# A change to a kernel

A Trainium2 kernel in raw Bass. Each change is traced through the code before it is run; then its result is given, and at the end why.

## The inputs

The reference program's inputs, by name, type and shape:

~~~text
x: float32 [1250, 1024]
src: int32 [21250]
dst: int32 [21250]
edge_type_8: int32 [21250]
L0_gnn_weight: float32 [8, 1024, 1024]
L0_gnn_root: float32 [1024, 1024]
L0_gnn_bias: float32 [1024]
L0_gnn_w_gate: float32 [2048, 1024]
L0_gnn_b_gate: float32 [1024]
L0_ffn_gate_w: float32 [8, 1024]
L0_ffn_w1: float32 [8, 1024, 256]
L0_ffn_w2: float32 [8, 256, 1024]
L0_ffn_w3: float32 [8, 1024, 256]
~~~

## The kernel

This version passes the check below. Parts that the changes do not touch are left out, as marked.

~~~python
import numpy as np
import concourse.bass as bass
from concourse import mybir
from contextlib import ExitStack
F32 = mybir.dt.float32
F32R = mybir.dt.float32r
BF16 = mybir.dt.bfloat16
I32 = mybir.dt.int32
U32 = mybir.dt.uint32
ALU = mybir.AluOpType
ACT = mybir.ActivationFunctionType
AX = mybir.AxisListType
P = 128
BANK = 512
EPS = 1e-5
GROUP = 2
def shapes(x, src, weight, w1, gate_w):
    s = {}
    s["N"], s["D"] = x.shape
    s["E"] = src.shape[0]
    s["R"] = weight.shape[0]
    s["X"], _, s["H"] = w1.shape
    s["NT"] = -(-s["N"] // P)
    s["NP"] = s["NT"] * P
    s["KC"] = s["D"] // P
    s["HC"] = s["H"] // P
    s["EFULL"] = s["E"] // P
    s["EREST"] = s["E"] - s["EFULL"] * P
    s["ECOLS"] = 168
    pad = GROUP * P
    groups = (s["E"] + s["NT"] * (pad - 1)) // pad
    s["ET"] = -(-groups // 2) * 2 * GROUP
    s["MT"] = (2 * s["N"] + s["X"] * (P - 1)) // P
    s["MTE"] = s["MT"] + s["MT"] % 2
    return s
def build_program(nc, x, src, dst, edge_type, weight, root, bias, w_gate, b_gate,
                  gate_w, w1, w2, w3, out):
    s = shapes(x, src, weight, w1, gate_w)
    N, D, R, X, H, NT, NP, KC, HC = (s[k] for k in ("N", "D", "R", "X", "H", "NT", "NP", "KC", "HC"))
    E, EFULL, EREST, ECOLS, ET, MT, MTE = (
# ... lines 41 to 51 stand in the diff
        class Zone:
            def __init__(self, start, length):
                self.at, self.end, self.start = start, start + length, start
            def put(self, name, shape, dt):
                n = size[dt] * int(np.prod(shape[1:]))
                n = -(-n // 32) * 32
                assert self.at + n <= self.end, (name, self.at + n - self.end)
                t = nc.alloc_sbuf_tensor_at(name, shape, dt, offset=self.at)
                self.at += n
                return t
        KB = 1024
        base = -(-nc.sbuf_base // 32) * 32
        LIMIT = nc.sbuf_base + nc.sbuf_bytes_remaining
        keep = Zone(base, 13 * KB // 2)
        OFF_T = base + 13 * KB // 2
        OFF_STAGE = OFF_T + 80 * KB
        OFF_YOUT = OFF_STAGE + 8 * KB
        OFF_W0 = OFF_YOUT + 8 * KB
        OFF_W1 = OFF_W0 + 32 * KB
        OFF_END = OFF_W1 + 32 * KB
        ident = keep.put("ident", [P, P], F32)
        iota = keep.put("iota", [P, 257], F32)
        lanes = keep.put("lanes", [P, 1], F32)
        mean = keep.put("mean", [P, NT], F32)
        rstd = keep.put("rstd", [P, NT], F32)
        edge_row = keep.put("edge_row", [P, ET], I32)
        edge_dst = keep.put("edge_dst", [P, ET], F32)
        edge_key = keep.put("edge_key", [P, ET], I32)
        edge_w = keep.put("edge_w", [P, ET], F32)
        tile_block = keep.put("tile_block", [P, ET], I32)
        tri = keep.put("tri", [P, P], BF16)
        ones = keep.put("ones", [P, P], BF16)
        acc = nc.alloc_sbuf_tensor_at("acc", [P, NT * D], F32, offset=OFF_END)
        def dram(name, shape, dt=F32):
            return nc.dram_tensor(name, shape, dt, kind="Internal").ap()
        Y = dram("Y", (R * NP, D))
        YX = dram("YX", (2, NP, D))
        INV = dram("INV", (KEYS, 1))
# ... lines 90 to 104 left out
        place_lo = z2.put("place_lo", [P, ECOLS], F32)
        place_hi = z2.put("place_hi", [P, ECOLS], F32)
        val_src = z2.put("val_src", [P, ECOLS], F32)
        val_dst = z2.put("val_dst", [P, ECOLS], F32)
        key_hi = z2.put("key_hi", [P, ECOLS], F32)
        key_lo = z2.put("key_lo", [P, ECOLS], F32)
        blk_base = z2.put("blk_base", [P, NT], F32)
        z2t = Zone(z2.at, LIMIT - z2.at)
        onehot = z2t.put("onehot", [P, NT, ECOLS], BF16)
        before = z2t.put("before", [P, NT, ECOLS], F32)
        within = z2t.put("within", [P, 3 * ECOLS], F32)
        ones_f = z2t.put("ones_f", [P, ECOLS], F32)
        edge_tmp = z2t.put("edge_tmp", [P, ECOLS], I32)
        dlo = z2t.put("dlo", [P, ECOLS], F32)
        blk = z2t.put("blk", [P, ECOLS], F32)
        typ = z2t.put("typ", [P, ECOLS], F32)
        posf = z2t.put("posf", [P, ECOLS], F32)
        src_i = z2t.put("src_i", [P, ECOLS], I32)
        dst_i = z2t.put("dst_i", [P, ECOLS], I32)
        typ_i = z2t.put("typ_i", [P, ECOLS], I32)
# ... lines 125 to 129 left out
        stat = z2t.put("stat", [P, NT, 2, 6], F32)
        aggr = z2t.put("aggr", [P, NT, 2], F32)
        tmp10 = z2t.put("tmp10", [P, 4, NT], F32)
        def x_tile(j):
            return x_first[:, j] if j < XA else x_last[:, j - XA]
        LN_GROUPS = ((0, 1), (1, 2), (2, 3), (3, 4), (4, 6), (6, 8), (8, NT))
        xin = [sem(f"x_loaded{j}") for j in range(NT)]
        edges_set, edges_in = sem("edges_set"), sem("edges_in")
        consts = sem("consts_ready")
        onehot_ready, totals_done, totals_read, tri_done, tri_read = (
            sem("block_onehot_ready"), sem("column_totals_done"), sem("column_totals_read"),
            sem("ranks_done"), sem("ranks_read"))
        pad_set = sem("pad_rows_set")
        norm_ready, tr_done, hi_done, lo_done = (
            sem("norm_ready"), sem("transposed"), sem("xhi_written"), sem("xlo_written"))
        var_ready, sqrt_ready = sem("var_ready"), sem("sqrt_ready")
        groups = [list(range(a, min(a + 3, NT))) for a in range(0, NT, 3)]
        stage = nc.alloc_sbuf_tensor_at("w_stage", [P, 2, 2, HALF], F32, offset=OFF_STAGE)
        w_early = nc.alloc_sbuf_tensor_at("w_early", [P, 2, 2, HALF], F32, offset=OFF_YOUT)
        yout = nc.alloc_sbuf_tensor_at("y_out", [P, 4, HALF], F32, offset=OFF_YOUT)
        whi = [nc.alloc_sbuf_tensor_at(f"whi{h}", [P, KC, HALF], F32R, offset=o)
               for h, o in enumerate((OFF_W0, OFF_W1))]
        wlo = [nc.alloc_sbuf_tensor_at(f"wlo{h}", [P, KC, HALF], F32R, offset=o + 16 * KB)
               for h, o in enumerate((OFF_W0, OFF_W1))]
        z2b = Zone(z2.at, LIMIT - z2.at)
        CPQ = 7
        SORT_R = ECOLS // (8 * CPQ)
        assert SORT_R * 8 * CPQ == ECOLS
        oh_lo = z2b.put("oh_lo", [P, CPQ, P], F32R)
        oh_val = z2b.put("oh_val", [P, CPQ, 2, ET], F32R)
        oh_khi = z2b.put("oh_khi", [P, CPQ, KHI], BF16)
        oh_klo = z2b.put("oh_klo", [P, CPQ, 256], BF16)
        placed = z2b.put("placed", [P, 2, ET], F32)
        placed_i = z2b.put("placed_i", [P, 3, ET], I32)
        tfl = z2b.put("tfl", [P, 4, ET], F32)
        inv = z2b.put("inv", [KHI, 256], F32)
        YB, PLACE_BANK, COUNT_BANK = 4, psum[6], psum[7]
        w_in = [sem(f"w_stage_loaded{i}") for i in range(2)]
        early_in = [sem(f"w_early_loaded{i}") for i in range(2)]
        def staged(r, h, q):
            if isinstance(r, int) and (r, h) == (0, 0):
                return (stage[:, q], w_in[q], 16) if q < 2 else (w_early[:, q - 2], early_in[q - 2], 16)
            return stage[:, q % 2], w_in[q % 2], 16 * (r * 4 + h * 2 + q // 2)
        w_hi, w_lo = sem("w_hi_written"), sem("w_lo_written")
# ... lines 174 to 181 stand in the diff
            return w[2 * q * P:(2 * q + 2) * P, h * HALF:(h + 1) * HALF].rearrange("(k p) n -> p k n", p=P)
        with nc.Block() as block:
            @block.sync
            def _(sp):
                def load(r, h, q, first=False):
                    n = r * 8 + h * 4 + q
                    if not first:
                        sp.wait_ge(w_lo, n - 1)
                    w = (weight[bass.ds(r, 1)].rearrange("a k n -> (a k) n") if not isinstance(r, int)
                         else root if r == R else weight[r])
                    place, arrived, _ = staged(r, h, q)
                    sp.dma_start(place, w_rows(w, q, h)).then_inc(arrived, 16)
                def store(r, h, j):
                    m = r * 2 * NT + h * NT + j
                    sp.wait_ge(y_evac, m + 1)
                    sp.dma_start(Y[bass.ds(r * NP + j * P, P), h * HALF:(h + 1) * HALF],
                                 yout[:, (h * NT + j) % YB]).then_inc(y_out[(h * NT + j) % YB], 16)
                def load_x(*tiles):
                    for j in tiles:
                        if j == NT - 1:
                            sp.wait_ge(pad_set, 1)
                        sp.dma_start(x_tile(j)[:rows(j)], x[j * P:j * P + rows(j), :]).then_inc(xin[j], 16)
                load_x(0)
# ... lines 205 to 226 left out
                with sp.Fori(1, R - 1) as r:
                    relation(r)
                relation(R - 1, last=True)
                for i in range(YB):
                    sp.wait_ge(y_out[i], 16 * (R * 2 * NT // YB))
            @block.scalar
            def _(act):
# ... lines 234 to 281 left out
                with act.Fori(1, R - 1) as r:
                    relation(r)
                relation(R - 1)
            @block.vector
            def _(dve):
# ... lines 287 to 291 left out
                def columns(r, part, first=False):
                    if not first:
                        dve.wait_ge(cols_used, (r - 1) * 8 + part)
                    for i in range(CPQ):
                        c = (r - 1) * 8 * CPQ + part * CPQ + i
                        at = bass.ds(c, 1)
                        v.tensor_scalar(oh_lo[:, i], iota[:, 0:P], place_lo[:, at], None, ALU.is_equal)
                        v.tensor_scalar(oh_val[:, i, 0], iota[:, 0:ET], place_hi[:, at], val_src[:, at],
                                        ALU.is_equal, ALU.mult)
                        v.tensor_scalar(oh_val[:, i, 1], iota[:, 0:ET], place_hi[:, at], val_dst[:, at],
                                        ALU.is_equal, ALU.mult)
                        v.tensor_scalar(oh_khi[:, i], iota[:, 0:KHI], key_hi[:, at], None, ALU.is_equal)
                        ins = v.tensor_scalar(oh_klo[:, i], iota[:, 0:256], key_lo[:, at], None, ALU.is_equal)
                    ins.then_inc(cols_ready, 1)
                def edge_places():
# ... lines 307 to 313 left out
                    for j in range(NT):
                        ins = v.tensor_scalar(onehot[:, j, :], blk[:], float(j), None, ALU.is_equal)
# ... lines 316 to 318 left out
                    step(v.tensor_scalar(dlo[:], dlo[:], 1.0, float(R), ALU.add, ALU.mult))
                    step(v.tensor_tensor(val_dst[:], dlo[:], typ[:], ALU.add))
# ... lines 321 to 324 left out
                    step(v.scalar_tensor_tensor(key_lo[:], dlo[:], float(R), typ[:], ALU.mult, ALU.add))
                    for g, js in enumerate(groups):
                        dve.wait_ge(totals_done, g + 1)
                        for n, j in enumerate(js):
                            step(v.tensor_tensor_scan(before[:, j, :], ones_f[:], psum[4 + g][:, n * ECOLS:(n + 1) * ECOLS],
                                                      0.0, ALU.mult, ALU.add))
                            step(v.tensor_copy(cnt_f[:, 0, j:j + 1], before[:, j, ECOLS - 1:ECOLS]))
                            ins = v.tensor_tensor(before[:, j, :], before[:, j, :],
                                                  psum[4 + g][:, n * ECOLS:(n + 1) * ECOLS], ALU.subtract)
                            step(ins)
                    shift = (GROUP * P).bit_length() - 1
                    step(v.tensor_scalar(cnt_i[:, 0, :], cnt_f[:, 0, :], float(GROUP * P - 1), None, ALU.add))
# ... lines 337 to 339 left out
                    step(v.tensor_tensor_scan(cnt_f[:, 2, :], ones_f[:, 0:NT], cnt_f[:, 1, :], 0.0, ALU.mult, ALU.add))
# ... lines 341 to 343 left out
                    for g, js in enumerate(groups):
                        dve.wait_ge(tri_done, g + 1)
                        w = len(js) * ECOLS
                        step(v.tensor_tensor(within[:, :w], psum[4 + g][:, :w],
                                             before[:, js[0]:js[-1] + 1, :].rearrange("p j c -> p (j c)"), ALU.add))
                        for n, j in enumerate(js):
                            cut = within[:, n * ECOLS:(n + 1) * ECOLS]
                            step(v.scalar_tensor_tensor(cut, cut, blk_base[:, j:j + 1], onehot[:, j, :],
                                                        ALU.add, ALU.mult))
                            step(v.tensor_tensor(posf[:], posf[:], cut, ALU.add))
# ... lines 354 to 365 left out
                def normalize(g):
                    a, b = LN_GROUPS[g]
                    for j in range(a, b):
                        dve.wait_ge(xin[j], 16)
                        v.bn_stats(stat[:, j, 0, :], x_tile(j)[:, 0:HALF])
                        step1(v.bn_stats(stat[:, j, 1, :], x_tile(j)[:, HALF:D]))
                        step1(v.bn_aggr(aggr[:, j, :], stat[:, j, :, :].rearrange("p a b -> p (a b)")))
                    v.tensor_scalar(tmp10[:, 0, a:b], aggr[:, a:b, 1], EPS, None, ALU.add).then_inc(var_ready, 1)
# ... lines 374 to 379 left out
                    step1(v.tensor_scalar(tmp10[:, 3, a:b], tmp10[:, 3, a:b], -0.5, 1.5, ALU.mult, ALU.add))
# ... lines 381 to 422 left out
                step(v.tensor_copy(placed[:], PLACE_BANK[:, 0:2 * ET].rearrange("p (a t) -> p a t", a=2)))
                step(v.tensor_scalar(inv[:], COUNT_BANK[0:KHI, 0:256], 1.0, None, ALU.max))
                v.reciprocal(inv[:], inv[:]).then_inc(inv_ready, 1)
                step(v.tensor_copy(placed_i[:, 0], placed[:, 1]))
                step(v.tensor_scalar(placed_i[:, 1], placed_i[:, 0], 3, None, ALU.arith_shift_right))
                step(v.tensor_copy(edge_dst[:], placed_i[:, 1]))
                step(v.tensor_scalar(placed_i[:, 2], placed_i[:, 0], R - 1, None, ALU.bitwise_and))
                step(v.tensor_copy(tfl[:, 0], placed_i[:, 2]))
                step(v.scalar_tensor_tensor(edge_row[:], tfl[:, 0], float(NP), placed[:, 0], ALU.mult, ALU.add))
                step(v.tensor_scalar(tfl[:, 1], iota[:, 0:ET], float(P), None, ALU.mult))
                step(v.memset(tfl[:, 2], 0.0))
                for j in range(1, NT):
                    step(v.scalar_tensor_tensor(tfl[:, 2], tfl[:, 1], blk_base[:, j:j + 1], tfl[:, 2],
                                                ALU.is_ge, ALU.add))
                step(v.tensor_copy(tile_block[:], tfl[:, 2]))
                step(v.scalar_tensor_tensor(tfl[:, 3], tfl[:, 2], float(P * R), placed[:, 1], ALU.mult, ALU.add))
                v.tensor_scalar(edge_key[:], tfl[:, 3], -float(R), 0.0, ALU.add, ALU.max).then_inc(key_ready, 1)
                with dve.Fori(1 + SORT_R, R - 1) as r:
                    relation(r, False)
                relation(R - 1, False)
            @block.gpsimd
            def _(pool):
                built = sem("built")
                nc.gpsimd.memset(ident[:], 0.0).then_inc(built, 1)
                nc.gpsimd.memset(tri[:], 1.0).then_inc(built, 1)
                pool.wait_ge(built, 2)
                nc.gpsimd.affine_select(out=ident[:], in_=ident[:], compare_op=ALU.not_equal, fill=1.0,
                                        base=0, pattern=[[-1, P]], channel_multiplier=1).then_inc(consts, 1)
                nc.gpsimd.affine_select(out=tri[:], in_=tri[:], compare_op=ALU.is_gt, fill=0.0,
                                        base=0, pattern=[[1, P]], channel_multiplier=-1).then_inc(consts, 1)
                nc.gpsimd.memset(ones[:], 1.0).then_inc(consts, 1)
                nc.gpsimd.iota(iota[:], pattern=[[1, 257]], base=0, channel_multiplier=0,
                               allow_small_or_imprecise_dtypes=True).then_inc(consts, 1)
                nc.gpsimd.iota(lanes[:], pattern=[[1, 1]], base=0, channel_multiplier=1,
                               allow_small_or_imprecise_dtypes=True).then_inc(consts, 1)
                pool.wait_ge(edges_set, 1)
                for tile, vec in ((src_i, src), (dst_i, dst), (typ_i, edge_type)):
                    pool.dma_start(tile[:, 0:EFULL], vec[0:EFULL * P].rearrange("(p c) -> p c", p=P)
                                   ).then_inc(edges_in, 16)
                    pool.dma_start(tile[0:EREST, EFULL:EFULL + 1],
                                   vec[EFULL * P:E].rearrange("(p c) -> p c", c=1)).then_inc(edges_in, 16)
                pool.wait_ge(inv_ready, 1)
# ... lines 465 to 477 stand in the diff
                def product(r, h, j, first=False):
                    m = r * 2 * NT + h * NT + j
                    slot = (h * NT + j) % YB
                    if first and h == 0:
                        pe.wait_ge(lo_done, 2 * (j + 1))
                    if not (first and h * NT + j < YB):
                        pe.wait_ge(y_evac, m + 1 - YB)
                    at = slice(j * P, (j + 1) * P)
                    for k in range(KC):
                        if j == 0 and k % 2 == 0:
                            pe.wait_ge(w_lo, r * 8 + h * 4 + k // 2 + 1)
                        pe.matmul(psum[slot][:], xhi[:, k, at], whi[h][:, k], start=(k == 0), stop=False)
                        pe.matmul(psum[slot][:], xhi[:, k, at], wlo[h][:, k], start=False, stop=False)
                        ins = pe.matmul(psum[slot][:], xlo[:, k, at], whi[h][:, k], start=False, stop=(k == KC - 1))
                    ins.then_inc(y_ready, 1)
                def columns(r, part, first=False, last=False):
                    pe.wait_ge(cols_ready, (r - 1) * 8 + part + 1)
                    for i in range(CPQ):
                        a, z = first and i == 0, last and i == CPQ - 1
                        pe.matmul(PLACE_BANK[:, 0:2 * ET], oh_lo[:, i],
                                  oh_val[:, i].rearrange("p a t -> p (a t)"), start=a, stop=z, skip_group_check=True)
                        ins = pe.matmul(COUNT_BANK[0:KHI, 0:256], oh_khi[:, i], oh_klo[:, i],
                                        start=a, stop=z, skip_group_check=True)
                    ins.then_inc(cols_used, 1)
                def ranks(left, done):
                    pe.wait_ge(onehot_ready, 1)
                    for g, js in enumerate(groups):
                        pe.matmul(psum[4 + g][:, :len(js) * ECOLS], left[:],
# ... lines 506 to 516 left out
                        ins.then_inc(tr_done, 1)
                pe.wait_ge(consts, 5)
                turn(0)
                turn(1)
                def relation(r, sorts, start=False, first=False, last=False):
                    for h in range(2):
                        for j in range(NT):
                            product(r, h, j, start)
                            if start and h == 0 and j + 2 < NT:
                                turn(j + 2)
                            if start and (h, j) == RANK_AFTER[0]:
                                ranks(ones, totals_done)
                            if start and (h, j) == RANK_AFTER[1]:
                                pe.wait_ge(totals_read, 1)
                                ranks(tri, tri_done)
                            if sorts and j % 2 == 1 and j < 8:
                                part = 4 * h + j // 2
                                columns(r, part, first and part == 0, last and part == 7)
                relation(0, False, start=True)
                relation(1, True, first=True)
                with pe.Fori(2, SORT_R) as r:
                    relation(r, True)
                relation(SORT_R, True, last=True)
                with pe.Fori(1 + SORT_R, R) as r:
# ... lines 541 to 547 stand in the diff
        sel = Zone(OFF_YOUT + 4 * KB, 4 * KB).put("sel", [P, SR, P], F32R)
        LAG_SPLIT, LAG_OUT = 3, 4
        w_in = [sem(f"w3_stage_loaded{i}") for i in range(2)]
        w_hi, w_lo, w_free = sem("w3_hi_written"), sem("w3_lo_written"), sem("w3_half_used")
        y_ready, y_evac = sem("y3_ready"), sem("y3_evacuated")
        y_out = [sem(f"y3_stored{i}") for i in range(2)]
        g_in = [sem(f"rows_gathered{i}") for i in range(GR)]
        sel_ready, g_hi, g_lo, g_used, acc_done = (
            sem("sel_ready"), sem("rows_hi"), sem("rows_lo"), sem("edge_tiles_used"), sem("pairs_accumulated"))
        def steps():
            half, t, later = NT * KC, 0, {}
            for c in range(4 * half):
                g, j, k = c // half, c % half // KC, c % KC
                yield "product", g, c % half
                if (c + 1 - KC) * ET // (4 * half - KC) > t:
                    yield "edges", t
                    t += 1
                if j == NT - 1 and k % 2 == 1 and g < 3:
                    later.setdefault(c + LAG_SPLIT, []).append(("split", g + 1, k // 2))
                if k == KC - 1:
                    later.setdefault(c + LAG_OUT, []).append(("evacuate", g, j))
                yield from later.pop(c, [])
            for c in sorted(later):
                yield from later[c]
        with nc.Block() as block:
            @block.sync
            def _(sp):
                def load(g, q):
                    n = 4 * (g - 1) + q
                    if n >= 2:
                        sp.wait_ge(w_lo, n - 1)
                    w = root if g < 2 else w_gate[D:2 * D, :]
                    sp.dma_start(stage[:, q % 2], w_rows(w, q, g % 2)).then_inc(w_in[q % 2], 16)
                for g in range(4):
                    for j in range(NT):
                        if j == 2 and g == 0:
                            load(1, 0)
                            load(1, 1)
                        if j == 2 and g == 3:
                            sp.wait_ge(w_lo, 12)
                            for q in (0, 1):
                                sp.dma_start(stage[:, q], w_rows(w_gate, q, 0)).then_inc(w_in[q], 16)
                        if j == NT - 1 and g < 3:
                            load(g + 1, 2)
                            load(g + 1, 3)
                        sp.wait_ge(y_evac, g * NT + j + 1)
                        sp.dma_start(YX[g // 2, j * P:(j + 1) * P, (g % 2) * HALF:(g % 2 + 1) * HALF],
                                     yout[:, j % 2]).then_inc(y_out[j % 2], 16)
                    if g < 2:
                        load(g + 2, 0)
                        load(g + 2, 1)
                for i in range(2):
# ... lines 600 to 617 stand in the diff
                    act.wait_ge(w_in[q % 2], 16 * (2 * (g - 1) + q // 2 + 1))
                    if q < 3:
                        act.wait_ge(w_free, 3 * (g - 1) + q + 1)
                    else:
# ... lines 622 to 628 stand in the diff
                                         scale=edge_w[:, t:t + 1]).then_inc(g_hi, 1)
                def evacuate(g, j):
                    act.wait_ge(y_ready, g * NT + j + 1)
                    if g * NT + j >= 2:
                        act.wait_ge(y_out[j % 2], 16 * (g * (NT // 2) + j // 2))
                    nc.scalar.activation(yout[:, j % 2], psum[j % 2][:], ACT.Copy).then_inc(y_evac, 1)
                for what, *n in steps():
                    if what == "edges":
                        edges_hi(*n)
                    elif what == "split":
                        split_hi(*n)
                    elif what == "evacuate":
                        evacuate(*n)
            @block.vector
            def _(dve):
                v = nc.vector
                def split_lo(g, q):
# ... lines 646 to 651 stand in the diff
                                           ghi[:, t % HR].bitcast(F32), ALU.mult, ALU.subtract).then_inc(g_lo, 1)
                def accumulate(n):
                    block_of = dve.value_load(tile_block[0:1, n * GROUP:n * GROUP + 1], min_val=0, max_val=NT - 1)
# ... lines 655 to 670 stand in the diff
                    accumulate(n)
            @block.tensor
            def _(pe):
                def product(g, j, k):
                    if k == 0 and g * NT + j >= 2:
                        pe.wait_ge(y_evac, g * NT + j - 1)
                    if g and j == 0 and k % 2 == 0:
                        pe.wait_ge(w_lo, 4 * (g - 1) + k // 2 + 1)
                    at = slice(j * P, (j + 1) * P)
                    pe.matmul(psum[j % 2][:], xhi[:, k, at], whi[0][:, k], start=(k == 0), stop=False)
                    pe.matmul(psum[j % 2][:], xhi[:, k, at], wlo[0][:, k], start=False, stop=False)
                    ins = pe.matmul(psum[j % 2][:], xlo[:, k, at], whi[0][:, k], start=False, stop=(k == KC - 1))
                    if k == KC - 1:
                        ins.then_inc(y_ready, 1)
                    elif j == NT - 1 and k % 2 == 1:
                        ins.then_inc(w_free, 1)
                def edges(t):
# ... lines 688 to 694 stand in the diff
                        bank = psum[2 + 2 * (n % 3) + c]
                        cols = slice(c * BANK, (c + 1) * BANK)
                        pe.matmul(bank[:], sel[:, t % SR], ghi[:, t % HR, cols], start=start, stop=False)
                        ins = pe.matmul(bank[:], sel[:, t % SR], glo[:, t % GR, cols], start=False, stop=stop)
                    ins.then_inc(g_used, 1)
                for what, *n in steps():
                    if what == "product":
                        product(n[0], n[1] // KC, n[1] % KC)
                    elif what == "edges":
                        edges(*n)
        wghi = nc.alloc_sbuf_tensor_at("wghi", [P, KC, D], F32R, offset=OFF_T)
        wglo = nc.alloc_sbuf_tensor_at("wglo", [P, KC, D], F32R, offset=OFF_T + 32 * KB)
        za, zb, zc = (Zone(OFF_T + 64 * KB, 16 * KB), Zone(OFF_YOUT, OFF_W1 - OFF_YOUT),
                      Zone(OFF_W1, OFF_END - OFF_W1))
        zd = Zone(after_acc, LIMIT - after_acc)
        uhi = za.put("uhi", [P, 2, D], F32R)
        ulo = za.put("ulo", [P, 2, D], F32R)
        u = zb.put("u", [P, 2, D], F32)
        xr = zb.put("xr", [P, 2, D], F32)
        zg = zb.put("zg", [P, 2, D], F32)
        th = zb.put("th", [P, 2, D], F32)
        xn = zb.put("xn", [P, 2, D], F32)
        x1 = zc.put("x1", [P, 2, D], F32)
# ... lines 718 to 721 left out
        gw_t = zd.put("gw_t", [P, KC, X], F32)
# ... lines 723 to 727 left out
        wg_early = [nc.alloc_sbuf_tensor_at(f"wg_early{i}", [P, 2, HALF], F32, offset=zc.start + 4 * KB * i)
# ... lines 729 to 746 left out
        with nc.Block() as block:
            @block.sync
            def _(sp):
# ... lines 750 to 767 left out
                sp.dma_start(gw_rows[0:X, :], gate_w).then_inc(small_in, 16)
# ... lines 769 to 794 left out
            def _(pool):
                pool.wait_ge(rows_in, 16)
                for j in range(NT):
# ... lines 798 to 802 left out
                    nc.gpsimd.tensor_tensor(zg[:, i], zg[:, i], bgate_b[:], ALU.add).then_inc(bg_done, 1)
                    nc.gpsimd.tensor_tensor(xr[:, i], xr[:, i], xn[:, i], ALU.add).then_inc(sum_done, 1)
            @block.scalar
            def _(act):
                def split_hi(n):
# ... lines 808 to 810 left out
                    nc.scalar.activation(wghi[:, 2 * q:2 * q + 2, h * HALF:(h + 1) * HALF], place,
                                         ACT.Copy).then_inc(w_hi, 1)
                def u_part(j):
                    for g in range(2):
# ... lines 815 to 817 left out
                        nc.scalar.activation(uhi[:, j % 2, g * BANK:(g + 1) * BANK], psum[g][:],
# ... lines 819 to 837 left out
                nc.scalar.activation(gw_t[:], psum[7][:, 0:KC * X].rearrange("p (k e) -> p k e", e=X),
# ... lines 839 to 847 left out
            def _(dve):
                v = nc.vector
                step = chain(dve)
                def split_lo(n):
                    h, q = n // 4, n % 4
                    dve.wait_ge(w_hi, n + 1)
                    at = (slice(None), slice(2 * q, 2 * q + 2), slice(h * HALF, (h + 1) * HALF))
                    v.tensor_tensor(wglo[at], wg_staged(n)[0], wghi[at].bitcast(F32), ALU.subtract).then_inc(w_lo, 1)
                def make_u(j):
                    dve.wait_ge(r_in[j % 2], 16 * (j // 2 + 1))
                    v.tensor_tensor(u[:, j % 2], u[:, j % 2], acc[:, j * D:(j + 1) * D], ALU.add).then_inc(u_done, 1)
                def u_low(j):
                    for g in range(2):
                        dve.wait_ge(uhi_done, 2 * j + g + 1)
                        at = (slice(None), j % 2, slice(g * BANK, (g + 1) * BANK))
# ... lines 863 to 868 left out
                def finish(j):
                    i = j % 2
                    dve.wait_ge(bg_done, j + 1)
                    for c in range(2):
                        dve.wait_ge(z_done, 2 * j + c + 1)
                        ins = v.tensor_tensor(zg[:, i, c * BANK:(c + 1) * BANK], psum[2 + 2 * i + c][:],
                                              zg[:, i, c * BANK:(c + 1) * BANK], ALU.add)
# ... lines 876 to 884 left out
                    v.tensor_tensor(x1[:, i], xr[:, i], th[:, i], ALU.add).then_inc(x1_done, 1)
                    dve.wait_ge(x1_done, j + 1)
                    v.bn_stats(st2[:, 0, :], x1[:, i, 0:HALF])
                    step(v.bn_stats(st2[:, 1, :], x1[:, i, HALF:D]))
                    step(v.bn_aggr(ag2[:], st2[:].rearrange("p a b -> p (a b)")))
                    v.tensor_scalar(rs[:, 0:1], ag2[:, 1:2], EPS, -0.5, ALU.add, ALU.mult)
                    step(v.tensor_scalar(rs[:, 1:2], ag2[:, 1:2], EPS, None, ALU.add))
                    step(v.tensor_scalar(rs_i[:, 0:1], rs[:, 1:2].bitcast(I32), 1, None, ALU.arith_shift_right))
                    step(v.tensor_scalar(rs_i[:, 1:2], rs_i[:, 0:1], -1.0, float(0x5F3759DF), ALU.mult, ALU.add))
                    y = rs_i[:, 1:2].bitcast(F32)
                    for n in range(3):
                        step(v.scalar_tensor_tensor(rs[:, 2:3], y, rs[:, 0:1], y, ALU.mult, ALU.mult))
                        step(v.scalar_tensor_tensor(rs[:, 3:4], rs[:, 2:3], 1.5, y, ALU.add, ALU.mult))
# ... lines 898 to 920 left out
            def _(pe):
# ... lines 922 to 935 left out
                def gate(j, c):
# ... lines 937 to 940 left out
                    for k in range(KC):
                        if j == 0 and k % 2 == 0:
                            pe.wait_ge(w_lo, 4 * c + k // 2 + 1)
                        at, cols = slice(k * P, (k + 1) * P), slice(c * BANK, (c + 1) * BANK)
                        bank = psum[2 + 2 * i + c]
                        pe.matmul(bank[:], uhi[:, i, at], wghi[:, k, cols], start=(k == 0), stop=False)
                        pe.matmul(bank[:], uhi[:, i, at], wglo[:, k, cols], start=False, stop=False)
                        ins = pe.matmul(bank[:], ulo[:, i, at], wghi[:, k, cols], start=False, stop=(k == KC - 1))
                    ins.then_inc(z_done, 1)
                def logits(j):
                    pe.wait_ge(tx_evac, 2 * (j + 1))
                    pe.wait_ge(gwt_evac, 1)
                    for k in range(KC):
                        ins = pe.matmul(LOGITS[:, j * X:(j + 1) * X], xn2t[:, k], gw_t[:, k],
# ... lines 955 to 958 left out
                for k in range(KC):
                    ins = pe.transpose(psum[7][:, k * X:(k + 1) * X], gw_rows[0:X, k * P:(k + 1) * P], ident[0:X, 0:X])
# ... lines 961 to 975 left out
        lg = z5.put("lg", [P, NT, X], F32)
        pr = z5.put("pr", [P, NT, X], F32)
# ... lines 978 to 982 left out
        oh_e = z5.put("oh_e", [P, X, C2], BF16)
        bef = z5.put("bef", [P, X, C2], F32)
        wit = z5.put("wit", [P, X, C2], F32)
        ce = z5.put("ce", [P, 4, X], F32)
        ce_i = z5.put("ce_i", [P, 2, X], I32)
# ... lines 988 to 1005 left out
        first_tile = z5.put("first_tile", [P, X], I32)
# ... lines 1007 to 1017 left out
        GX = 4
# ... lines 1019 to 1026 left out
        assert 16 * C2 * MTE <= 24 * KB
# ... lines 1028 to 1046 left out
        assert HC == 2 and 2 * H == BANK
        score_ready, out_stored = sem("scores_placed"), sem("out_stored")
        with nc.Block() as block:
            @block.sync
            def _(sp):
                for e in range(X):
# ... lines 1053 to 1067 left out
            def _(pool):
                nc.gpsimd.iota(tok_f[:], pattern=[[P, NT]], base=1, channel_multiplier=1,
                               allow_small_or_imprecise_dtypes=True).then_inc(rt_iota, 1)
                pool.wait_ge(rt_idx, 1)
                def gather(i):
                    if i >= GX:
                        pool.wait_ge(xt_done, 2 * (i - GX + 1))
                    nc.gpsimd.indirect_dma_start(
                        out=xg[:, i % GX], out_offset=None, in_=XN2,
                        in_offset=bass.IndirectOffsetOnAxis(ap=tok_i[:, i:i + 1], axis=0)).then_inc(xg_in[i % GX], 16)
# ... lines 1078 to 1087 left out
                def add_out(i):
# ... lines 1089 to 1092 left out
                    nc.gpsimd.indirect_dma_start(
                        out=X1, out_offset=bass.IndirectOffsetOnAxis(ap=add_i[:, i:i + 1], axis=0),
                        in_=ye[:, i % 2], in_offset=None, compute_op=ALU.add).then_inc(ye_out[i % 2], 16)
# ... lines 1096 to 1108 left out
            def _(act):
# ... lines 1110 to 1112 left out
                def hi_x(i):
# ... lines 1114 to 1116 left out
                    for g in range(2):
                        act.wait_ge(xt_done, 2 * i + g + 1)
                        a.activation(xthi[:, s, g * BANK:(g + 1) * BANK], psum[2 + g][:], ACT.Copy).then_inc(xt_hi, 1)
                def lo_x(i):
                    s = i % 2
                    for g in range(2):
                        act.wait_ge(xt_left, 2 * i + g + 1)
                        a.activation(xtlo[:, s, g * BANK:(g + 1) * BANK], psum[2 + g][:], ACT.Copy).then_inc(xt_lo, 1)
# ... lines 1125 to 1143 left out
                def evacuate(i):
                    s = i % 2
                    for c in range(2):
# ... lines 1147 to 1154 left out
                        a.activation(ye[:, s, c * BANK:(c + 1) * BANK], psum[5 + c][:], ACT.Copy,
# ... lines 1156 to 1172 left out
            def _(dve):
# ... lines 1174 to 1177 left out
                step(v.tensor_reduce(red[:, 0, :], LOGITS[:, 0:NT * X].rearrange("p (j e) -> p j e", e=X), AX.X, ALU.max))
                v.tensor_tensor(lg[:], LOGITS[:, 0:NT * X].rearrange("p (j e) -> p j e", e=X),
                                red[:, 0, :].unsqueeze(2).to_broadcast([P, NT, X]), ALU.subtract).then_inc(rt_lg, 1)
                dve.wait_ge(rt_exp, 1)
                step(v.tensor_reduce(red[:, 1, :], pr[:], AX.X, ALU.add))
                step(v.reciprocal(red[:, 2, :], red[:, 1, :]))
                step(v.tensor_tensor(pr[:], pr[:], red[:, 2, :].unsqueeze(2).to_broadcast([P, NT, X]), ALU.mult))
# ... lines 1185 to 1191 left out
                step(v.tensor_scalar(past[:, 0:1], lanes[:], float(LASTP), float(X), ALU.is_ge, ALU.mult))
                step(v.tensor_scalar(sel_f[:, NT - 1, :], sel_f[:, NT - 1, :], past[:, 0:1], None, ALU.add))
                for e in range(X):
                    ins = v.tensor_scalar(oh_e[:, e, :], flat(sel_f[:]), float(e), None, ALU.is_equal)
# ... lines 1196 to 1198 left out
                TOT = psum[4][:, 0:X * C2].rearrange("p (e c) -> p e c", e=X)
                for e in range(X):
                    ins = v.tensor_tensor_scan(bef[:, e, :], ones_e[:], TOT[:, e, :], 0.0, ALU.mult, ALU.add)
# ... lines 1202 to 1204 left out
                step(v.tensor_scalar(ce_i[:, 0, :], ce[:, 0, :], float(P - 1), None, ALU.add))
                step(v.tensor_scalar(ce_i[:, 1, :], ce_i[:, 0, :], 7, 7, ALU.arith_shift_right, ALU.logical_shift_left))
                step(v.tensor_copy(ce[:, 1, :], ce_i[:, 1, :]))
                step(v.tensor_tensor_scan(ce[:, 2, :], ones_e[:, 0:X], ce[:, 1, :], 0.0, ALU.mult, ALU.add))
                step(v.tensor_tensor(ce[:, 3, :], ce[:, 2, :], ce[:, 1, :], ALU.subtract))
                step(v.tensor_scalar(te[:, 0, :], iota[:, 0:MTE], float(P), None, ALU.mult))
                step(v.memset(te[:, 1, :], 0.0))
                for e in range(1, X):
                    step(v.scalar_tensor_tensor(te[:, 1, :], te[:, 0, :], ce[:, 3, e:e + 1], te[:, 1, :],
                                                ALU.is_ge, ALU.add))
# ... lines 1215 to 1218 left out
                step(v.tensor_tensor(wit[:], bef[:], psum[5][:, 0:X * C2].rearrange("p (e c) -> p e c", e=X), ALU.add))
                step(v.tensor_tensor(wit[:], wit[:], ce[:, 3, :].unsqueeze(2).to_broadcast([P, X, C2]), ALU.add))
                step(v.tensor_tensor(wit[:], wit[:], oh_e[:], ALU.mult))
                step(v.tensor_reduce(pos[:], wit[:].rearrange("p e c -> p c e"), AX.X, ALU.add))
                step(v.tensor_scalar(past[:, 1:2], past[:, 0:1], float(P * 256 // X), None, ALU.mult))
                step(v.tensor_scalar(pos[:, C2 - 2:C2], pos[:, C2 - 2:C2], past[:, 1:2], None, ALU.add))
# ... lines 1225 to 1230 left out
                step(v.tensor_copy(tok_c[:], tok_f[:].unsqueeze(2).to_broadcast([P, NT, 2])))
                step(v.tensor_copy(sc[:, 0], top[:, :, 0:2]))
                v.tensor_tensor(sc[:, 1], top[:, :, 0:2], sc[:, 0].bitcast(F32), ALU.subtract)
                step(v.tensor_tensor(tile_hot[:], iota[:, 0:MTE].unsqueeze(1).to_broadcast([P, C2, MTE]),
                                     p_hi[:].unsqueeze(2).to_broadcast([P, C2, MTE]), ALU.is_equal))
                for n, val in enumerate((tok_c[:], sc[:, 0].bitcast(F32), sc[:, 1].bitcast(F32))):
                    v.tensor_tensor(place_val[:, :, n], tile_hot[:],
                                    flat(val).unsqueeze(2).to_broadcast([P, C2, MTE]), ALU.mult)
                for c in range(C2):
                    v.tensor_scalar(poh_lo[:, c], iota[:, 0:P], p_lo[:, c:c + 1], None,
                                    ALU.is_equal).then_inc(rt_poh, 1)
                dve.wait_ge(rt_tok, 1)
                step(v.tensor_scalar(tok_s[:], psum[7][:, 0:MTE], -1.0, 0.0, ALU.add, ALU.max))
                v.tensor_copy(tok_i[:], tok_s[:]).then_inc(rt_idx, 1)
                step(v.tensor_copy(score[:, 1], psum[7][:, 2 * MTE:3 * MTE]))
                step(v.tensor_scalar(lane_row[:], lanes[:], float(NP + 1), None, ALU.add))
                step(v.tensor_tensor(score[:, 0], psum[7][:, MTE:2 * MTE], score[:, 1], ALU.add))
                step(v.tensor_scalar(add_s[:, 0], psum[7][:, 0:MTE], 0.5, lane_row[:], ALU.is_lt, ALU.mult))
                step(v.scalar_tensor_tensor(add_s[:, 1], psum[7][:, 0:MTE], -1.0, add_s[:, 0], ALU.add, ALU.add))
                v.tensor_copy(add_i[:], add_s[:, 1]).then_inc(score_ready, 1)
                v.tensor_scalar(minus[:], ident[:], -1.0, None, ALU.mult).then_inc(minus_ready, 1)
                for e in range(X):
# ... lines 1253 to 1271 left out
            def _(pe):
                pe.wait_ge(rt_oh, 1)
                pe.matmul(psum[4][:, 0:X * C2], ones[:], oh_e[:].rearrange("p e c -> p (e c)"),
                          start=True, stop=True).then_inc(rt_tot, 1)
                pe.matmul(psum[5][:, 0:X * C2], tri[:], oh_e[:].rearrange("p e c -> p (e c)"),
# ... lines 1277 to 1282 left out
                def expert_of(i):
                    return pe.value_load(tile_expert[0:1, i:i + 1], min_val=0, max_val=X - 1)
# ... lines 1285 to 1297 left out
                def less_hi_x(i):
                    s = i % 2
                    for g in range(2):
                        pe.wait_ge(xt_hi, 2 * i + g + 1)
                        pe.matmul(psum[2 + g][:], minus[:], xthi[:, s, g * BANK:(g + 1) * BANK], start=False,
# ... lines 1303 to 1307 left out
                def hidden(i, c, expert, slot):
# ... lines 1309 to 1315 left out
                    for k in range(4 * c, 4 * c + 4):
                        at = slice(k * P, (k + 1) * P)
                        w_hi = w13hi[:, bass.ds(slot, 1), k].rearrange("p a n -> p (a n)")
                        w_lo = w13lo[:, bass.ds(slot, 1), k].rearrange("p a n -> p (a n)")
# ... lines 1320 to 1333 left out
                def outputs(i, expert, slot):
# ... lines 1335 to 1337 left out
                    for c in range(2):
                        if i >= 1:
                            pe.wait_ge(ye_evac[c], i)
                        cols = slice(c * BANK, (c + 1) * BANK)
                        for k in range(HC):
                            at = slice(k * P, (k + 1) * P)
                            w_hi = w2hi[:, bass.ds(slot, 1), k, cols].rearrange("p a n -> p (a n)")
                            w_lo = w2lo[:, bass.ds(slot, 1), k, cols].rearrange("p a n -> p (a n)")
# ... lines 1346 to 1392 left out
~~~

## The check

Each version is built for the chip and then run in the instruction-level simulator with its race detector on. The run must end, and the outputs must be finite and agree with the reference within bounds. A version can fail by a data race, a semaphore race, a deadlock, NaN or inf, wrong values, a read of memory that it has not written, or a refusal by the build. The simulator fills memory that was never written with NaN and refuses most reads of bytes that still belong to an earlier tile. The race detector takes semaphore waits and drains, with what follows from them, as order. Queue order serves between TensorE's matmuls and transposes, except in the row-tile case below; on another engine it does not order a compute instruction's write after an earlier compute instruction's read, whatever the distance. It also counts as data races, when nothing orders them, two engines on one PSUM bank and 32-partition quadrant, reads included; two matmuls from different row tiles of one tiling mode into one bank and quadrant; and two Pool instructions in which different Q7 cores both read or both write the same 16 partitions, the cores being counted from each operand's start partition. A wait on an engine's compute instruction covers its earlier compute instructions. Most reads of SBUF or PSUM bytes last written under another tensor's name are refused, padding included.

## Change 1, to the kernel above

~~~diff
--- before.py
+++ after.py
@@ -41,11 +41,12 @@
         s[k] for k in ("E", "EFULL", "EREST", "ECOLS", "ET", "MT", "MTE"))
     LASTP = N - (NT - 1) * P
     HALF = D // 2
-    assert ECOLS >= EFULL + (EREST > 0) and HALF == BANK and D == 1024 and R == 8 and X == 8
+    assert ET % 4 == 0 and ECOLS >= EFULL + (EREST > 0) and HALF == BANK and D == 1024 and R == 8 and X == 8
     KEYS = NP * R
     KHI = KEYS // 256
     with ExitStack() as ctx:
-        psum = [ctx.enter_context(nc.psum_tensor(f"bank{i}", [P, BANK], F32)) for i in range(8)]
+        banks = ctx.enter_context(nc.psum_tensor("banks", [P, 8 * BANK], F32))
+        psum = [banks[:, i * BANK:(i + 1) * BANK] for i in range(8)]
         def sem(name):
             return ctx.enter_context(nc.semaphore(name))
         size = {F32: 4, F32R: 4, BF16: 2, I32: 4, U32: 4}
@@ -174,8 +175,8 @@
         y_ready, y_evac = sem("y_ready"), sem("y_evacuated")
         y_out = [sem(f"y_stored{i}") for i in range(YB)]
         cols_ready, cols_used = sem("onehots_ready"), sem("onehots_used")
-        acc_set, inv_ready, inv_out, key_ready, w_gathered = (
-            sem("acc_set"), sem("inv_ready"), sem("inv_stored"), sem("keys_ready"), sem("edge_w_gathered"))
+        acc_set, inv_ready, inv_out, key_ready = (
+            sem("acc_set"), sem("inv_ready"), sem("inv_stored"), sem("keys_ready"))
         RANK_AFTER = ((0, NT - 1), (1, 3))
         FIRST_SPLITS, FIRST_LOADS = (3, 5, 7, 8), (4, 6, 8, 9)
         def w_rows(w, q, h):
@@ -465,13 +466,8 @@
                 pool.dma_start(INV.rearrange("(a b) c -> a (b c)", b=256), inv[:]).then_inc(inv_out, 16)
                 pool.wait_ge(inv_out, 16)
                 pool.wait_ge(key_ready, 1)
-                for t in range(ET):
-                    nc.gpsimd.indirect_dma_start(
-                        out=edge_w[:, t:t + 1], out_offset=None, in_=INV,
-                        in_offset=bass.IndirectOffsetOnAxis(ap=edge_key[:, t:t + 1], axis=0)).then_inc(w_gathered, 16)
                 for j in range(NT):
                     pool.dma_start(acc[:, j * D:(j + 1) * D], bias.partition_broadcast(P)).then_inc(acc_set, 16)
-                pool.wait_ge(w_gathered, 16 * ET)
                 pool.wait_ge(acc_set, 16 * NT)
             @block.tensor
             def _(pe):
@@ -541,7 +537,7 @@
                     relation(r, False)
         z3 = Zone(OFF_W1, OFF_END - OFF_W1)
         after_acc = OFF_END + 4 * NT * D
-        GR, HR, SR = 5, 3, 4
+        GR, HR, SR, SG = 5, 3, 8, 4
         gath = z3.put("gathered", [P, GR, D], F32)
         glo = nc.alloc_sbuf_tensor_at("glo", [P, GR, D], F32R, offset=z3.start)
         ghi = z3.put("ghi", [P, HR, D], F32R)
@@ -600,18 +596,15 @@
                     sp.wait_ge(y_out[i], 16 * 2 * NT)
             @block.gpsimd
             def _(pool):
-                for t in range(ET + 1):
-                    if t < ET:
-                        if t >= GR:
-                            pool.wait_ge(g_used, t - GR + 1)
-                        nc.gpsimd.indirect_dma_start(
-                            out=gath[:, t % GR], out_offset=None, in_=Y,
-                            in_offset=bass.IndirectOffsetOnAxis(ap=edge_row[:, t:t + 1], axis=0)).then_inc(g_in[t % GR], 16)
-                    if t:
-                        if t - 1 >= SR:
-                            pool.wait_ge(g_used, t - SR)
-                        nc.gpsimd.tensor_scalar(sel[:, (t - 1) % SR], iota[:, 1:P + 1], edge_dst[:, t - 1:t], None,
-                                                ALU.is_equal).then_inc(sel_ready, 1)
+                for t in range(ET):
+                    if t >= GR:
+                        pool.wait_ge(g_used, t - GR + 1)
+                    nc.gpsimd.indirect_dma_start(
+                        out=gath[:, t % GR], out_offset=None, in_=Y,
+                        in_offset=bass.IndirectOffsetOnAxis(ap=edge_row[:, t:t + 1], axis=0)).then_inc(g_in[t % GR], 16)
+                    nc.gpsimd.indirect_dma_start(
+                        out=edge_w[:, t:t + 1], out_offset=None, in_=INV,
+                        in_offset=bass.IndirectOffsetOnAxis(ap=edge_key[:, t:t + 1], axis=0)).then_inc(g_in[t % GR], 16)
             @block.scalar
             def _(act):
                 def split_hi(g, q):
@@ -622,7 +615,7 @@
                         act.wait_ge(y_ready, g * NT)
                     nc.scalar.activation(whi[0][:, 2 * q:2 * q + 2, :], stage[:, q % 2], ACT.Copy).then_inc(w_hi, 1)
                 def edges_hi(t):
-                    act.wait_ge(g_in[t % GR], 16 * (t // GR + 1))
+                    act.wait_ge(g_in[t % GR], 32 * (t // GR + 1))
                     if t >= HR:
                         act.wait_ge(g_used, t - HR + 1)
                     nc.scalar.activation(ghi[:, t % HR], gath[:, t % GR], ACT.Copy,
@@ -646,6 +639,14 @@
                     dve.wait_ge(w_hi, 4 * (g - 1) + q + 1)
                     v.tensor_tensor(wlo[0][:, 2 * q:2 * q + 2, :], stage[:, q % 2],
                                     whi[0][:, 2 * q:2 * q + 2, :].bitcast(F32), ALU.subtract).then_inc(w_lo, 1)
+                def places(n):
+                    if SG * (n + 1) > SR:
+                        dve.wait_ge(g_used, SG * (n + 1) - SR)
+                    at = SG * n % SR
+                    v.tensor_tensor(sel[:, at:at + SG],
+                                    iota[:, 1:P + 1].unsqueeze(1).to_broadcast([P, SG, P]),
+                                    edge_dst[:, SG * n:SG * (n + 1)].unsqueeze(2).to_broadcast([P, SG, P]),
+                                    ALU.is_equal).then_inc(sel_ready, 1)
                 def edges_lo(t):
                     dve.wait_ge(g_hi, t + 1)
                     v.scalar_tensor_tensor(glo[:, t % GR], gath[:, t % GR], edge_w[:, t:t + 1],
@@ -655,16 +656,19 @@
                     dve.wait_ge(g_used, GROUP * (n + 1))
                     if n:
                         dve.wait_ge(acc_done, n)
-                    for c in range(2):
-                        at = bass.ds(block_of * D + c * BANK, BANK)
-                        ins = v.tensor_tensor(acc[:, at], acc[:, at], psum[2 + 2 * (n % 3) + c][:], ALU.add)
-                    ins.then_inc(acc_done, 1)
+                    at = bass.ds(block_of * D, D)
+                    v.tensor_tensor(acc[:, at], acc[:, at], banks[:, (2 + 2 * (n % 3)) * BANK:(4 + 2 * (n % 3)) * BANK],
+                                    ALU.add).then_inc(acc_done, 1)
+                places(0)
+                places(1)
                 for what, *n in steps():
                     if what == "edges":
                         t = n[0]
                         edges_lo(t)
                         if t >= HR and (t - HR) % GROUP == GROUP - 1:
                             accumulate((t - HR) // GROUP)
+                        if t % SG == 2 and SR <= t + 2 < ET:
+                            places((t + 2) // SG)
                     elif what == "split":
                         split_lo(*n)
                 for n in range((ET - HR) // GROUP, ET // GROUP):
@@ -688,7 +692,7 @@
                     n = t // GROUP
                     if n >= 3 and t % GROUP == 0:
                         pe.wait_ge(acc_done, n - 2)
-                    pe.wait_ge(sel_ready, t + 1)
+                    pe.wait_ge(sel_ready, t // SG + 1)
                     pe.wait_ge(g_lo, t + 1)
                     start, stop = t % GROUP == 0, t % GROUP == GROUP - 1
                     for c in range(2):
~~~

### Trace

1. The hunks, in order:
   - Hunk 1 asserts `ET % 4 == 0` and replaces eight PSUM tensors by one `banks` [P, 4096] F32, with `psum[i]` as 512-column slices.
   - Hunk 2 removes the semaphore `w_gathered`.
   - Hunk 3 removes the gathers into `edge_w` and their wait from the first block.
   - Hunk 4 sets SR from 4 to 8 and adds SG = 4, which changes the shape of `sel`.
   - Hunk 5 rewrites the Pool stream of the second block: row gather and `edge_w` gather per tile, both on `g_in[t % GR]`; the `sel` build leaves Pool.
   - Hunk 6 makes the ACT wait 32 per round.
   - Hunk 7 adds `places(n)` on VectorE, writing four `sel` slots per instruction.
   - Hunk 8 makes `accumulate` one 1024-column add and places the `places` calls.
   - Hunk 9 makes the PE wait `t // SG + 1`.

2. PSUM layout. `banks` is 128 x 4096 x 4 bytes = 16 KiB per partition, all of PSUM, so it can only start at bank 0. Slice i covers bytes 2048*i to 2048*i+2047, exactly one bank. Uses such as `psum[slot][:]`, `COUNT_BANK[0:KHI, 0:256]` and `psum[4 + g][:, :w]` slice a view again, as `x_tile(j)[:, 0:HALF]` does. Each printed matmul output stays inside one slice. Does the shared name upset open accumulation groups? On the chip a start flag clears one bank x quadrant, so groups in different slices are independent. How the group check is keyed is not printed, and PLACE/COUNT already skip it.

3. Assertion. `s["ET"] = -(-groups // 2) * 2 * GROUP` with GROUP = 2 is a multiple of 4, so the assert holds. ET of at least 8 is needed by `places(1)`. ECOLS = 168 must hold EFULL plus any rest, and is also fixed by SORT_R; with E of the order of 168*128 edges, ET is far above 8.

4. Space of `sel`. [P, 8, 128] F32R is 8*128*4 = 4096 bytes, and its Zone is 4 KB, so `assert self.at + n <= self.end` meets equality. The zone is OFF_YOUT+4 KB to +8 KB, ending at OFF_W0. The printed stores of the second block use `yout[:, j % 2]`, that is slots 0 and 1, OFF_YOUT to +4 KB. No overlap. The first block's stores from slots 2 and 3 are waited for by `sp.wait_ge(y_out[i], 16 * (R * 2 * NT // YB))`. Every `sel` slot is written under the name `sel` before PE reads it, if step 7 holds.

5. The moved gather. `edge_w` is read in `edges_hi` (scale) and `edges_lo`. Who writes it first? The new Pool gather of column t. Its index `edge_key` was guarded by `pool.wait_ge(key_ready, 1)`, and its source INV by `pool.wait_ge(inv_out, 16)`; both waits remain in the first block, on the same engine. No printed line of the first block reads `edge_w`. `acc_set` is still waited for in full.

6. Semaphore `g_in`. GR = 5. Tile 0: two DMAs of 16 on `g_in[0]`, ACT waits 32*(0+1) = 32. Tile 5: Pool first waits `g_used` >= 1, then adds 32 to reach 64; ACT waits 64. Tile 12 on `g_in[2]`: ACT waits 32*3 = 96. Can increments of another round fill the count? The DMA page warns that two in-flight DMAs sharing a semaphore break a partial wait. Here round k+1 is issued only after `g_used` passes tile t-5, which PE signals after `g_lo`, which follows `g_hi`, which follows the ACT wait for the full count. Within a round the wait needs all 32, so both have landed. VectorE waits `g_hi` >= t+1 before reading `edge_w[:, t:t+1]` and `gath`, which carries the order. The last tile's DMAs are awaited too, by its `edges_hi`. Closed.

7. `places`. Calls: n = 0 and 1 at the start without waits (4 and 8 are not above SR = 8). Then the test `t % SG == 2 and SR <= t + 2 < ET`: t = 2 gives 4, skipped; t = 6 gives n = 2; t = 10 gives n = 3; t = ET-6 gives n = ET/4 - 1, the last; t = ET-2 gives ET, skipped. Every group is built once, in order. Slots: n = 2 has `at` = 8 % 8 = 0, n = 3 has 4. PE reads `sel[:, t % SR]`: t = 8 reads slot 0, t = 15 slot 7, with `sel_ready` >= 3 and 4. This agrees.

8. Overwrite of `sel`. n = 2 waits `g_used` >= 12-8 = 4: tiles 0 to 3 are finished, precisely the users of slots 0 to 3. n = 3 waits 8, tiles 4 to 7. The increment sits on the tile's last matmul, and a wait on it covers earlier matmuls. The earlier VectorE write is ordered through PE's wait on `sel_ready`.

9. Could VectorE hang there? At t = 6 `edges_lo(6)` runs, then `accumulate((6-3)//2)` = n 1, which already waits `g_used` >= 4; `places(2)` waits the same 4. At t = 10, `accumulate(3)` waits 8 and `places(3)` waits 8. So `places` adds no stronger wait. PE tile 8 needs `sel_ready` 3, issued after `edges_lo(6)`, while g_used 4 needs only group 0 and `g_lo` up to 4. ACT's tile t needs `g_used` t-2, and Pool's needs t-4. No cycle.

10. Operands of `places`. Output [P, 4, 128] F32R, inputs `iota[:, 1:P + 1]` broadcast over the middle and `edge_dst[:, SG*n:SG*(n+1)]` broadcast over the last dim, all [P, 4, 128] from partition 0. `tile_hot` uses the same form of broadcast, and `wlo` is an F32R VectorE output. The comparison is unchanged, so the one-hot values are the same. `iota` and `edge_dst` were written in the first block under their names.

11. The merged add. n % 3 = 0, 1, 2 reads columns 1024-2047, 2048-3071, 3072-4095: banks 2-3, 4-5, 6-7, matching `psum[2 + 2 * (n % 3) + c]`. One PSUM input and one SBUF input is allowed on VectorE, and the Trainium skill's advanced details state that one instruction may read several PSUM banks. The `acc` slice ends at most at (NT-1)*D + D = NT*D, inside `acc`.

12. Bank conflict under the wider read? `accumulate(n)` waits `g_used` >= 2(n+1), after both banks' last matmul. PE reuses the pair at n+3 after `acc_done` >= n+1, raised by the single add over both. Meanwhile PE is on other pairs or on banks 0 and 1. Consecutive adds on `acc` are ordered by `dve.wait_ge(acc_done, n)`. Closed.

13. Removing `sel` from Pool leaves only waits and DMAs in its printed second-block stream, so no Pool pair arises. The removed `g_used` wait for `sel` is replaced by that in `places`.

14. No fault was found. The riskiest accesses are the shared-semaphore read of `edge_w`, closed by `act.wait_ge(g_in[t % GR], 32 * (t // GR + 1))` with Pool's `g_used` wait, and the two-bank read, closed by `pe.wait_ge(acc_done, n - 2)`. What remains uncertain is the treatment of the single PSUM tensor and unprinted uses of `psum`. The forecast is that the version passes.

Verdict before the run: it passes the check (chance of passing: 86 in 100).

### Result

The version passed the check. It also gave the right result on a Trainium2 chip.

## Why change 1 passed

A near version failed with a semaphore race:

~~~text
SemaphoreRace: Pool (I-3002) waits for semaphore $144 edge_w_gathered >= 16, which can be met by Pool (I-2996) (incremented it to 16) and also by Pool (I-2999) (incremented it to 32): on hardware the wait may pass after either.
~~~

From that version to this one:

~~~diff
--- before.py
+++ after.py
@@ -155,5 +155,4 @@
         z2b = Zone(z2.at, LIMIT - z2.at)
         CPQ = 7
-        W_FLIGHT = 2
         SORT_R = ECOLS // (8 * CPQ)
         assert SORT_R * 8 * CPQ == ECOLS
@@ -177,6 +176,6 @@
         y_out = [sem(f"y_stored{i}") for i in range(YB)]
         cols_ready, cols_used = sem("onehots_ready"), sem("onehots_used")
-        acc_set, inv_ready, inv_out, key_ready, w_gathered = (
-            sem("acc_set"), sem("inv_ready"), sem("inv_stored"), sem("keys_ready"), sem("edge_w_gathered"))
+        acc_set, inv_ready, inv_out, key_ready = (
+            sem("acc_set"), sem("inv_ready"), sem("inv_stored"), sem("keys_ready"))
         RANK_AFTER = ((0, NT - 1), (1, 3))
         FIRST_SPLITS, FIRST_LOADS = (3, 5, 7, 8), (4, 6, 8, 9)
@@ -468,13 +467,6 @@
                 pool.wait_ge(inv_out, 16)
                 pool.wait_ge(key_ready, 1)
-                for t in range(ET):
-                    if t >= W_FLIGHT:
-                        pool.wait_ge(w_gathered, 16 * (t - W_FLIGHT + 1))
-                    nc.gpsimd.indirect_dma_start(
-                        out=edge_w[:, t:t + 1], out_offset=None, in_=INV,
-                        in_offset=bass.IndirectOffsetOnAxis(ap=edge_key[:, t:t + 1], axis=0)).then_inc(w_gathered, 16)
                 for j in range(NT):
                     pool.dma_start(acc[:, j * D:(j + 1) * D], bias.partition_broadcast(P)).then_inc(acc_set, 16)
-                pool.wait_ge(w_gathered, 16 * ET)
                 pool.wait_ge(acc_set, 16 * NT)
             @block.tensor
@@ -611,4 +603,7 @@
                         out=gath[:, t % GR], out_offset=None, in_=Y,
                         in_offset=bass.IndirectOffsetOnAxis(ap=edge_row[:, t:t + 1], axis=0)).then_inc(g_in[t % GR], 16)
+                    nc.gpsimd.indirect_dma_start(
+                        out=edge_w[:, t:t + 1], out_offset=None, in_=INV,
+                        in_offset=bass.IndirectOffsetOnAxis(ap=edge_key[:, t:t + 1], axis=0)).then_inc(g_in[t % GR], 16)
             @block.scalar
             def _(act):
@@ -621,5 +616,5 @@
                     nc.scalar.activation(whi[0][:, 2 * q:2 * q + 2, :], stage[:, q % 2], ACT.Copy).then_inc(w_hi, 1)
                 def edges_hi(t):
-                    act.wait_ge(g_in[t % GR], 16 * (t // GR + 1))
+                    act.wait_ge(g_in[t % GR], 32 * (t // GR + 1))
                     if t >= HR:
                         act.wait_ge(g_used, t - HR + 1)
~~~

The easiest place to break was the `edge_w` gather, which now shares `g_in[t % GR]` with the row gather. Tile 0 puts two DMAs on `g_in[0]`, worth 32, and `act.wait_ge(g_in[t % GR], 32 * (t // GR + 1))` waits for the whole sum. Tile 5 uses that semaphore again only after `pool.wait_ge(g_used, t - GR + 1)`, here 1. PE raises it after `g_lo`, which follows `g_hi` and so ACT's wait. No increment of a later round can therefore help to meet an earlier wait.

The near version kept every `edge_w` gather on one `w_gathered` with `W_FLIGHT = 2`. At t = 2 Pool waits for 16 * (2 - 2 + 1) = 16 while two gathers are in flight. The message says that >= 16 can be met by I-2996 or by I-2999, likely the gathers of t = 0 and t = 1.

The deciding rule comes from the message, and the Trainium skill's DMA page agrees: two in-flight DMAs on one semaphore can fill a partial count, so each in-flight slot that is waited for on its own needs its own semaphore. In that version the early wait only paced further gathers into other columns, and `pool.wait_ge(w_gathered, 16 * ET)` still covered the data; harm on a chip looks unlikely, not run.

The trace in hindsight. The forecast was right. Step 6 decided it: 32 for tile 0, 64 for tile 5 and 96 for tile 12 recount correctly, and the `g_used` chain separates the rounds. Steps 7 to 9, 11 and 12 also recount correctly.

Step 3's "ET is far above 8" rested on a rough figure for E, which the input list gives as 21250. The needed bound follows anyway: `LN_GROUPS` ending in `(8, NT)` implies NT of at least 9, so `groups` is at least 2295 // 256 = 8 and ET at least 16.

Step 2 left the treatment of one `banks` tensor open, and step 14 unprinted uses of `psum`; the passed check settles both for this build. The chip run was right as well.

To carry over. When several in-flight DMAs share a semaphore, check that every increment which a wait does not count is ordered after that wait or after the increments that the wait counts.
